# A change to a kernel

A Trainium2 kernel in raw Bass. Each change is traced through the code before it is run; then its result is given, and at the end why.

## The inputs

From the reference program:

~~~python
kernel_name = 'mk_xattn_ffn_d1_seqx_r8_98c636'
~~~

The reference program's inputs, by name, type and shape:

~~~text
x: float32 [4, 256, 128]
ctx_2048: float32 [4, 512, 256]
L0_xattn_Wq: float32 [128, 1024]
L0_xattn_Wkv: float32 [256, 2048]
L0_xattn_null_kv: float32 [2, 64]
L0_xattn_Wout: float32 [1024, 128]
L0_xattn_ln_scale: float32 [128]
L0_xattn_ln_bias: float32 [128]
L0_ffn_ln1_w: float32 [128]
L0_ffn_ln2_w: float32 [128]
L0_ffn_wq: float32 [128, 128]
L0_ffn_wk: float32 [128, 64]
L0_ffn_wv: float32 [128, 64]
L0_ffn_wo: float32 [128, 128]
L0_ffn_router_w: float32 [128, 8]
L0_ffn_w_gate: float32 [8, 128, 448]
L0_ffn_w_up: float32 [8, 128, 448]
L0_ffn_w_down: float32 [8, 448, 128]
~~~

## The kernel

This version passes the check below. Parts that the changes do not touch are left out, as marked.

~~~python
from contextlib import ExitStack
import concourse.bass as bass
from concourse import mybir
F32 = mybir.dt.float32
F32R = mybir.dt.float32r
BF16 = mybir.dt.bfloat16
U32 = mybir.dt.uint32
ALU = mybir.AluOpType
ACT = mybir.ActivationFunctionType
AX_X = mybir.AxisListType.X
P = 128
BANK = 512
# ... lines 13 to 15 left out
QT = N // P
# ... lines 17 to 23 left out
FH, KV, HD = 16, 8, 8
REP = FH // KV
F_SCALE = float(HD) ** -0.5
# ... lines 27 to 40 left out
        last = dve.bn_stats(stats[:, t, :], src(t))
# ... lines 42 to 44 left out
        last = dve.bn_aggr(mean_var[:, t, :], stats[:, t, :])
# ... lines 46 to 50 left out
def project(pe, k, b, u, out):
    kind, i, *t = UNITS[u % NU]
    if kind == "c":
        if i == 0:
            pe.wait_ge(k.ctx_in, (b + u // NU + 1) * 16)
        for t in range(KT):
            last = pe.transpose(out[:, t * P:(t + 1) * P], k.ctx_raw[:, t, i * P:(i + 1) * P], k.ident[:, :])
# ... lines 58 to 69 left out
def projected_heads(act, k, u, src, before):
# ... lines 71 to 73 left out
        last = act.activation(k.cT_hi[:, i, :], src[:, :], ACT.Copy)
    elif kind == "k":
        act.activation(k.keys[0:DH, 2 * i, :], src[0:DH, :], ACT.Copy)
        last = act.activation(k.keys[DH:P, 2 * i + 1, :], src[DH:P, :], ACT.Copy)
    else:
        last = act.activation(k.vals[:, t[0], i * (H // 2):(i + 1) * (H // 2), 0:DH],
                              src[:, :].rearrange("p (h d) -> p h d", d=DH), ACT.Copy)
    last.then_inc(k.proj_hi, 1)
def projected_tails(dve, k, u, src, before):
# ... lines 83 to 85 left out
        last = dve.tensor_tensor(k.cT_lo[:, i, :], src[:, :], f(k.cT_hi[:, i, :]), ALU.subtract)
    elif kind == "k":
        h = 2 * i
        dve.tensor_tensor(k.keys[DH:P, h, :], src[0:DH, :], f(k.keys[0:DH, h, :]), ALU.subtract)
        last = dve.tensor_tensor(k.keys[0:DH, h + 1, :], src[DH:P, :], f(k.keys[DH:P, h + 1, :]), ALU.subtract)
    else:
        v = k.vals[:, t[0], i * (H // 2):(i + 1) * (H // 2), :]
        last = dve.tensor_tensor(v[:, :, DH:2 * DH], src[:, :].rearrange("p (h d) -> p h d", d=DH),
                                 f(v[:, :, 0:DH]), ALU.subtract)
    last.then_inc(k.proj_lo, 1)
def load_and_split(nc, k, dram):
    with ExitStack() as ctx:
        def sb(name, shape, dt=F32):
            return ctx.enter_context(nc.sbuf_tensor(name, shape, dt))
# ... lines 100 to 130 left out
        def twice(ap):
            return ap.unsqueeze(2).broadcast_to([P, H, 2, DH])
        @block.sync
        def _(sp):
            sp.dma_start(k.x[:, :, :], in_tiles(dram["x"])).then_inc(x_in, 16)
            sp.dma_start(k.ident[:, :], dram["identity"]).then_inc(const_in, 16)
# ... lines 137 to 173 left out
        def _(pool):
# ... lines 175 to 178 left out
            pool.tensor_scalar(shifted[:, :], mean_var[:, :, 1], LN_EPS, 1.0, ALU.add, ALU.mult).then_inc(x_shifted, 1)
            pool.wait_ge(x_shifted, 1)
            pool.tensor_tensor(rstd[:, :], shifted[:, :], k.inv_root[:, :].broadcast_to([P, TT]), ALU.pow).then_inc(x_rstd, 1)
# ... lines 182 to 186 left out
        def _(dve):
# ... lines 188 to 202 left out
            dve.tensor_copy(diagonal, nv_col[:, :].broadcast_to([DH, H])).then_inc(diag_set, 1)
            dve.wait_ge(wq_in, 16)
            dve.tensor_tensor(nk_wq[:, :, :], wq_raw[:, :, :], nk_row[:, :].unsqueeze(1).broadcast_to([P, H, DH]),
                              ALU.mult).then_inc(w0_mul, 1)
            dve.wait_ge(w0_mul, 1)
            dve.tensor_reduce(w0[:, :], nk_wq[:, :, :], AX_X, ALU.add).then_inc(w0_ready, 1)
# ... lines 209 to 222 left out
        def _(pe):
# ... lines 224 to 237 left out
            for t in range(TT):
                last = pe.transpose(pT[t // 4][:, (t % 4) * P:(t % 4 + 1) * P], xn[:, t, :], k.ident[:, :])
# ... lines 240 to 255 left out
def cross_attention(nc, k, dram):
    with ExitStack() as ctx:
        def sb(name, shape, dt=F32):
            return ctx.enter_context(nc.sbuf_tensor(name, shape, dt))
# ... lines 260 to 265 left out
        neg_max, bias, d0, e0, row_sum, total, rinv = (
            sb(n, [P, H, QT]) for n in ("neg_max", "bias", "d0", "e0", "row_sum", "total", "rinv"))
# ... lines 268 to 281 left out
        t_ps, t_hi_s, t_lo_s = sem("t_ps"), sem("t_hi_s"), sem("t_lo_s")
# ... lines 283 to 288 left out
        def units(h, last_batch):
            return [(u, (q_whole, proj_bank)[i]) for i, u in enumerate(AT.get(h, ())) if u is not None and not (last_batch and u >= NU)]
        block = ctx.enter_context(nc.Block())
        def null_score(b, h, t, n=1):
            tiles = k.s0n[:, bass.ds((b + h // H) * QT + t, n), h % H:h % H + 1]
            return tiles.rearrange("p t h -> p (t h)")
        @block.sync
        def _(sp):
            context = dram["ctx_2048"].rearrange("b (t p) c -> p b t c", p=P)
            sp.dma_start(k.bias_row[:, :], dram["L0_xattn_ln_bias"].partition_broadcast(P)).then_inc(bias_in, 16)
            at = 0
            for name, heads in (("L0_ffn_wq", FH), ("L0_ffn_wk", KV), ("L0_ffn_wv", KV)):
                sp.dma_start(k.wqkv[:, at:at + heads, :], dram[name].rearrange("c (h d) -> c h d", d=HD)).then_inc(w_in, 16)
                at += heads
# ... lines 303 to 310 left out
            with sp.Fori(0, B - 1) as b:
                sp.wait_ge(k.proj_ps, b * NU + CT)
                sp.dma_start(k.ctx_raw[:, :, :], context[:, bass.ds(b + 1, 1), :, :].rearrange("p b t c -> p (b t) c")).then_inc(k.ctx_in, 16)
            sp.wait_ge(tables_in, 7 * 16)
        @block.tensor
        def _(pe):
            def unit(b, h, u, out):
                if out is q_whole:
                    pe.wait_ge(q_lo_s, b * H + h + 4)
                elif AT[h][0] is not None:
# ... lines 321 to 326 left out
            def project_q(b, h, last_batch):
                if h >= 1:
                    pe.wait_ge(q_lo_s, b * H + h)
                for u, out in units(h - 4, last_batch):
                    if out is q_whole:
                        pe.wait_ge(k.proj_lo, b * NU + u + 1)
                for i, (w, x) in enumerate(((k.wq_hi, k.xnT_hi), (k.wq_hi, k.xnT_lo), (k.wq_lo, k.xnT_hi))):
                    last = pe.matmul(q_bank, w[:, h % H, :, :].rearrange("p a d -> p (a d)"),
                                     x[:, bass.ts(b + h // H, N)], start=i == 0, stop=i == 2)
# ... lines 336 to 347 left out
            def transpose_probs(b, h):
                pe.wait_ge(p_norm_s, b * H * QT + QT * (h + 1))
                for half in range(2):
                    g = 2 * h + half
                    if h >= 1:
                        pe.wait_ge(t_lo_s, b * 2 * H + g - 1)
                    for j in range(2):
                        for t in range(QT):
                            kt = 2 * half + j
                            last = pe.transpose(t_bank[half][:, j * N + t * P:j * N + (t + 1) * P],
                                                p_norm[:, h % 2, t, kt * P:(kt + 1) * P], k.ident[:, :])
                    last.then_inc(t_ps, 1)
            def weighted_values(b, h):
                pe.wait_ge(t_lo_s, b * 2 * H + 2 * h + 2)
# ... lines 362 to 378 left out
            def null_probs(b, last_batch):
                pe.wait_ge(p0_batch_s, b + 1)
                pe.wait_ge(k.proj_lo, (b + 1) * NU + (0 if last_batch else 9))
                for t in range(QT):
                    last = pe.transpose(proj_bank[0:H, t * P:(t + 1) * P], p0_batch[:, t, :], k.ident[:, :])
# ... lines 384 to 389 left out
            def steps(b, which, last_batch=False):
                end = H if last_batch else which.stop + 4
                for h in which:
                    if 0 <= h < end:
                        transpose_probs(b, h)
                    if h == H + 1:
                        null_probs(b, last_batch)
                    for u, out in units(h, last_batch):
                        unit(b, h, u, out)
                    if 0 <= h - 1 < end:
                        weighted_values(b, h - 1)
                    if 0 <= h - 2 < end:
                        project_out(b, h - 2)
                    if h + 4 < end:
                        project_q(b, h + 4, last_batch)
                    if 0 <= h + 3 < end:
# ... lines 406 to 413 left out
        def _(act):
# ... lines 415 to 433 left out
            def probs_head(b, h, half):
                g = 2 * h + half
                act.wait_ge(t_ps, b * 2 * H + g + 1)
                if h >= 2:
                    act.wait_ge(o_ps, b * H + h - 1)
                act.activation(pT_hi[:, h % 2, 2 * half:2 * half + 2, :],
                               t_bank[half][:, :].rearrange("p (j n) -> p j n", j=2), ACT.Copy).then_inc(t_hi_s, 1)
            def steps(b, which, last_batch=False):
                end = H if last_batch else which.stop + 3
                for h in which:
                    if 0 <= h + 3 < end:
                        q_head(b, h + 3)
                    if 0 <= h < end:
                        probs_head(b, h, 0)
                        probs_head(b, h, 1)
# ... lines 449 to 451 left out
                    for u, src in units(h, last_batch):
                        if src is q_whole:
                            projected_heads(act, k, u, src, b * NU + u)
                    if 0 <= h + 2 < end:
                        exponential(b, h + 2, 0)
                        exponential(b, h + 2, 1)
                    for u, src in units(h, last_batch):
                        if src is proj_bank:
                            projected_heads(act, k, u, src, b * NU + u)
                    if 0 <= h + 2 < end:
                        null_exponential(b, h + 2)
                    if 0 <= h - 1 < end:
                        o_head(b, h - 1)
                    if h == H + 1:
                        act.wait_ge(y_ps, b + 1)
                        act.activation(k.yT[:, bass.ts(b, N)], y_bank[:, 0:N], ACT.Copy).then_inc(y_out, 1)
            act.sem_inc(y_out, 1)
# ... lines 469 to 473 left out
        def _(dve):
# ... lines 475 to 480 left out
            def maximum(b, h, t):
                dve.wait_ge(s_ps, b * H * QT + QT * h + t + 1)
                dve.tensor_reduce(neg_max[:, h % H, t:t + 1], s_bank[t][:, :], AX_X, ALU.max, negate=True).then_inc(max_s, 1)
            def shift(b, h, t):
                dve.wait_ge(max_s, b * H * QT + QT * h + t + 1)
                dve.scalar_tensor_tensor(bias[:, h % H, t:t + 1], neg_max[:, h % H, t:t + 1], X_SCALE, null_score(b, h, t),
                                         ALU.mult, ALU.min).then_inc(bias_s, 1)
            def inverse_sum(b, h):
                dve.wait_ge(total_s, b * H + h + 1)
                dve.reciprocal(rinv[:, h % H, :], total[:, h % H, :]).then_inc(rinv_s, 1)
# ... lines 491 to 496 left out
            def probs_tail(b, h, half):
                g = 2 * h + half
                dve.wait_ge(t_hi_s, b * 2 * H + g + 1)
                if h >= 2:
                    dve.wait_ge(o_ps, b * H + h - 1)
                dve.tensor_tensor(pT_lo[:, h % 2, 2 * half:2 * half + 2, :],
                                  t_bank[half][:, :].rearrange("p (j n) -> p j n", j=2),
                                  f(pT_hi[:, h % 2, 2 * half:2 * half + 2, :]), ALU.subtract).then_inc(t_lo_s, 1)
            def steps(b, which, last_batch=False):
                end = H if last_batch else which.stop + 3
                for h in which:
                    if 0 <= h + 2 < end:
                        maximum(b, h + 2, 0)
                    if 0 <= h + 3 < end:
                        q_tail(b, h + 3)
                    if 0 <= h + 2 < end:
# ... lines 513 to 515 left out
                    if 0 <= h < end:
                        probs_tail(b, h, 0)
                        probs_tail(b, h, 1)
                    if h == H - 1:
                        dve.wait_ge(p0_s, (b + 1) * H)
                        dve.tensor_copy(p0_batch[:, :, :], p0[:, bass.ts(b, QT), :]).then_inc(p0_batch_s, 1)
# ... lines 522 to 524 left out
                    for u, src in units(h, last_batch):
                        projected_tails(dve, k, u, src, b * NU + u)
                    if 0 <= h + 2 < end:
                        inverse_sum(b, h + 2)
                    if 0 <= h - 1 < end:
                        o_tail(b, h - 1)
            dve.sem_inc(p0_lo_s, 1)
# ... lines 532 to 536 left out
        def _(pool):
            def normalise_probs(b, h):
# ... lines 539 to 542 left out
                pool.tensor_tensor(total[:, h % H, :], row_sum[:, h % H, :], e0[:, h % H, :], ALU.add).then_inc(total_s, 1)
# ... lines 544 to 546 left out
                pool.tensor_tensor(p0[:, bass.ds((b + h // H) * QT, QT), h % H:h % H + 1].rearrange("p t h -> p (t h)"),
                                   e0[:, h % H, :], rinv[:, h % H, :], ALU.mult).then_inc(p0_s, 1)
                for t in range(QT):
                    pool.tensor_scalar(p_norm[:, h % 2, t, :], p_raw[:, h % 2, t, :], rinv[:, h % H, t:t + 1], 1.0,
                                       ALU.mult, ALU.mult).then_inc(p_norm_s, 1)
            pool.wait_ge(bias_in, 16)
            pool.tensor_tensor(k.x[:, :, :], k.x[:, :, :], over_tiles(k.bias_row), ALU.add)
            pool.wait_ge(w_in, 4 * 16)
            pool.tensor_tensor(k.wqkv[:, :, :], k.wqkv[:, :, :], k.ln1_col[:, :].unsqueeze(2).broadcast_to([P, FH + 2 * KV, HD]),
# ... lines 556 to 564 left out
    def sb(name, shape, dt=F32):
        return ctx.enter_context(nc.sbuf_tensor(name, shape, dt))
    def sem(name):
        return ctx.enter_context(nc.semaphore(name))
    def bank(name, shape=(P, BANK)):
        return ctx.enter_context(nc.psum_tensor(name, list(shape), F32))
    return sb, sem, bank
def over_tiles(row, tiles=TT):
    return row[:, :].unsqueeze(1).broadcast_to([P, tiles, D])
def residual_and_projections(nc, k, dram):
    with ExitStack() as ctx:
        sb, sem, bank = stage_helpers(nc, ctx)
# ... lines 577 to 582 left out
        turned = sb("turned", [P, TT, FH + KV, HD])
        pY = [bank(f"p_y{i}", (P, 4, D)) for i in range(2)]
        pH = [bank(f"p_h{i}") for i in range(2)]
        pQ = [bank(f"p_qkv{i}", (P, 2, FH + 2 * KV, HD)) for i in range(4)]
# ... lines 587 to 594 left out
        def rotate(engine, which, i, heads, dst):
            n = heads.stop - heads.start
            engine.wait_ge(qkv_s, 2 * i + 2)
            for par in range(QT):
                tiles = slice(4 * i + par, 4 * i + 4, QT)
                src, out = k.qkv[:, tiles, heads, :], turned[:, tiles, heads, :]
                sin_b = k.sin[:, par, :].unsqueeze(1).unsqueeze(1)
                for a, b in ((0, HD // 2), (HD // 2, 0)):
                    last = engine.tensor_tensor(out[:, :, :, a:a + HD // 2], src[:, :, :, b:b + HD // 2],
                                                sin_b[:, :, :, a:a + HD // 2].broadcast_to([P, 2, n, HD // 2]), ALU.mult)
            last.then_inc(turned_s[which], 1)
            engine.wait_ge(turned_s[which], i + 1)
            for par in range(QT):
                src = k.qkv[:, 4 * i + par:4 * i + 4:QT, heads, :]
                last = engine.tensor_tensor(src, src, k.cos[:, par, :].unsqueeze(1).unsqueeze(1).broadcast_to([P, 2, n, HD]), ALU.mult)
# ... lines 610 to 612 left out
            engine.tensor_tensor(dst[:, tiles, :, :], k.qkv[:, tiles, heads, :], turned[:, tiles, heads, :], ALU.add)
        @block.gpsimd
        def _(pool):
# ... lines 616 to 619 left out
                pool.wait_ge(pool_step, count[0])
            def inverse_root(dst, src, eps):
                link(pool.tensor_scalar(dst, src, eps, 1.0, ALU.add, ALU.mult))
                return pool.tensor_tensor(dst, dst, k.inv_root[:, :].broadcast_to([P, TT // 2]), ALU.pow)
            for i in range(2):
                t = slice(4 * i, 4 * i + 4)
                pool.wait_ge(y_var, 2 * i + 2)
                inverse_root(rstd_y[:, t], mv_y[:, t, 1], RMS_EPS).then_inc(y_rstd, 1)
            for i in range(2):
                t = slice(4 * i, 4 * i + 4)
                pool.wait_ge(x1_var, 2 * i + 2)
                link(inverse_root(rstd_x[:, t], mv_x[:, t, 1], LN_EPS))
                link(pool.tensor_tensor(square[:, t], rstd_x[:, t], rstd_x[:, t], ALU.mult))
                link(pool.tensor_tensor(var_z[:, t], square[:, t], mv_x[:, t, 1], ALU.mult))
                link(inverse_root(rms_z[:, t], var_z[:, t], RMS_EPS))
                pool.tensor_tensor(to_h[:, t], rms_z[:, t], rstd_x[:, t], ALU.mult).then_inc(to_h_s, 1)
            for t in range(TT):
                pool.tensor_scalar(k.z[:, t, :], k.x1[:, t, :], mv_x[:, t, 0:1], rstd_x[:, t:t + 1], ALU.subtract, ALU.mult)
            for i in range(2):
                rotate(pool, 1, i, slice(FH, FH + KV), k.rk)
        @block.scalar
        def _(act):
            for i in range(2):
                act.wait_ge(hT_ps, i + 1)
                act.activation(hT[:, i * BANK:(i + 1) * BANK], pH[i][:, :], ACT.Copy).then_inc(hT_s, 1)
            for i in range(4):
                act.wait_ge(qkv_ps, i + 1)
                act.activation(k.qkv[:, 2 * i:2 * i + 2, :, :], pQ[i][:, :, :, :], ACT.Copy).then_inc(qkv_s, 1)
        @block.tensor
        def _(pe):
            for t in range(TT):
                last = pe.transpose(pY[t // 4][:, t % 4, :], k.yT[:, t * P:(t + 1) * P], k.ident[:, :])
                if t % 4 == 3:
                    last.then_inc(y_ps, 1)
            for i in range(2):
                pe.wait_ge(h_s, i + 1)
                for t in half(i):
                    last = pe.transpose(pH[i][:, (t % 4) * P:(t % 4 + 1) * P], h[:, t, :], k.ident[:, :])
                last.then_inc(hT_ps, 1)
            for t in range(TT):
                if t % 4 == 0:
                    pe.wait_ge(hT_s, t // 4 + 1)
                last = pe.matmul(pQ[t // 2][:, t % 2, :, :], hT[:, t * P:(t + 1) * P], k.wqkv[:, :, :], start=True, stop=True)
                if t % 2:
                    last.then_inc(qkv_ps, 1)
        @block.vector
        def _(dve):
            for i in range(2):
                dve.wait_ge(y_ps, i + 1)
                token_stats(dve, half(i), lambda t: pY[i][:, t % 4, :], stats_y, mv_y, y_var, 2 * i + 2)
            for i in range(2):
                for t in half(i):
                    last = dve.scalar_tensor_tensor(yn[:, t, :], pY[i][:, t % 4, :], mv_y[:, t, 0:1], k.scale_row[:, :],
                                                    ALU.subtract, ALU.mult)
                last.then_inc(yn_s, 1)
                dve.wait_ge(yn_s, i + 1)
                dve.wait_ge(y_rstd, i + 1)
                for t in half(i):
                    last = dve.scalar_tensor_tensor(k.x1[:, t, :], yn[:, t, :], rstd_y[:, t:t + 1], k.x[:, t, :],
                                                    ALU.mult, ALU.add)
                last.then_inc(x1_s, 1)
                dve.wait_ge(x1_s, i + 1)
                token_stats(dve, half(i), lambda t: k.x1[:, t, :], stats_x, mv_x, x1_var, 2 * i + 2)
            for i in range(2):
                dve.wait_ge(to_h_s, i + 1)
                for t in half(i):
                    last = dve.tensor_scalar(h[:, t, :], k.x1[:, t, :], mv_x[:, t, 0:1], to_h[:, t:t + 1], ALU.subtract, ALU.mult)
                last.then_inc(h_s, 1)
            for i in range(2):
                rotate(dve, 0, i, slice(0, FH), k.rq)
def self_attention(nc, k, dram):
    with ExitStack() as ctx:
        sb, sem, bank = stage_helpers(nc, ctx)
        STACK = 4 * HD
        GROUPS = FH * STACK // P
        VW = 2 * HD + 1
        q_quad = sb("q_quad", [P, 2, QT, FH, 4, HD], F32R)
        k_quad = sb("k_quad", [P, 2, QT, FH, 4, HD], F32R)
        v_all, v_pair = sb("v_all", [P, TT, KV, VW], F32R), sb("v_pair", [P, QT, KV, VW], F32R)
        qT_all, kT_all = sb("qT_all", [P, GROUPS, TOK], F32R), sb("kT_all", [P, GROUPS, TOK], F32R)
# ... lines 700 to 715 stand in the diff
        s_ps, max_s, p_exp, t_ps, t_hi_s, t_lo_s, o_ps, o_s, g_ps, sum_s, ao_s = (
            sem(f"{n}4") for n in ("s_ps", "max_s", "p_exp", "t_ps", "t_hi_s", "t_lo_s", "o_ps", "o_s", "g_ps",
                                   "sum_s", "ao_s"))
        FIRST, BODY = range(-3, 2), range(2, KV + 2)
        block = ctx.enter_context(nc.Block())
        def keys1(ap):
            return ap.rearrange("p (j t n) -> p j t n", j=REP, t=QT)[:, :, 1, :]
        def diagonal(ap):
            return ap.rearrange("p (c n) -> p c n", n=P)[:, 0::QT + 1, :]
        def key_slot(b, a):
            return k_quad[:, b % 2, :, :, a, :].rearrange("p t (g r) d -> p (t g) r d", r=REP)
        def key_heads(b):
            return k.rk[:, b * QT:(b + 1) * QT, :, :].rearrange("p t g d -> p (t g) d").unsqueeze(2)\
                .broadcast_to([P, QT * KV, REP, HD])
        @block.sync
        def _(sp):
            sp.dma_start(mask_f[:, :], dram["causal"]).then_inc(mask_in, 16)
            fetch_pair(sp, k, dram, 0)
        @block.gpsimd
        def _(pool):
            ones = k.one[:, :]
            def group(b, g):
                for dst, src in ((qT, qT_all), (kT, kT_all)):
                    last = pool.tensor_tensor(dst[:, g, :], f(src[:, g, bass.ds(b * N, N)]), ones.broadcast_to([P, N]), ALU.mult)
                last.then_inc(group_s, 1)
            def values(b, half):
                heads = slice(half * KV // 2, (half + 1) * KV // 2)
                pool.tensor_tensor(v_pair[:, :, heads, :], f(v_all[:, bass.ds(b * QT, QT), heads, :]),
                                   ones.unsqueeze(2).unsqueeze(3).broadcast_to([P, QT, KV // 2, VW]), ALU.mult).then_inc(v_s, 1)
            pool.wait_ge(qT_all_s, 1)
            pool.wait_ge(kT_all_s, 1)
            for g in range(GROUPS):
                group(0, g)
            pool.wait_ge(v_lo_s, 1)
            for half in range(2):
                values(0, half)
            pool.wait_ge(qT_all_s, B)
            pool.wait_ge(kT_all_s, B)
            split_pair(pool, k, 0, 0)
            with pool.Fori(0, B - 1) as b:
                for g in range(GROUPS):
                    pool.wait_ge(s_ps, b * KV + 2 * g + 2)
                    group(b + 1, g)
                for half in range(2):
                    pool.wait_ge(o_ps, b * KV + (half + 1) * (KV // 2))
                    values(b + 1, half)
        @block.tensor
        def _(pe):
            def features_first(b, u):
                src = q_quad if u < 2 else k_quad
                pe.wait_ge(quad_lo, b + 1)
                if b >= 1:
                    pe.wait_ge(qT_all_s if u < 2 else kT_all_s, b)
                for i in range(2):
                    g = 2 * (u % 2) + i
                    for t in range(QT):
                        last = pe.transpose(s_bank[u][:, i * N + t * P:i * N + (t + 1) * P],
                                            f(src[:, b % 2, t, 4 * g:4 * g + 4, :, :]).rearrange("p h a d -> p (h a d)"),
                                            k.ident[:, :])
                last.then_inc(qkT_ps, 1)
            def scores(b, p):
                if p % 2 == 0:
                    pe.wait_ge(group_s, b * GROUPS + p // 2 + 1)
                if p >= 2:
                    pe.wait_ge(p_exp, b * KV + p - 1)
                group = p % KV // 2
                for j in range(REP):
                    r = STACK * ((REP * p + j) % 4)
                    out = s_bank[(p % 2) * REP + j]
                    for t in range(QT):
                        pe.matmul(out[:, t * N:(t + 1) * N], qT[r:r + STACK, group, t * P:(t + 1) * P],
                                  kT[r:r + STACK, group, :], start=t == 0, stop=False)
                for j in range(REP):
                    last = pe.matmul(diagonal(s_bank[(p % 2) * REP + j]), ident_b[:, :], mask[:, :], start=False, stop=True)
                last.then_inc(s_ps, 1)
            def transpose_probs(b, p):
# ... lines 792 to 799 stand in the diff
                                            k.ident[:, :])
# ... lines 801 to 809 stand in the diff
                pe.wait_ge(t_lo_s, b * 2 * KV + 2 * p + 2)
                if p >= 1:
                    pe.wait_ge(o_s, b * KV + p)
                for i, x in enumerate((pT_hi, pT_lo)):
                    pe.matmul(o_bank[0:VW, :], v_pair[:, 0, p % KV, :], x[:, p % 2, 0:KEYS0], start=i == 0, stop=False)
                for i, x in enumerate((pT_hi, pT_lo)):
# ... lines 816 to 847 stand in the diff
            pe.wait_ge(consts_s, 2)
            pe.wait_ge(kT_all_s, B)
            pe.wait_ge(qT_all_s, B)
            steps(0, FIRST)
            with pe.Fori(0, B - 1) as b:
                steps(b, BODY)
            steps(B - 1, BODY, True)
        @block.scalar
        def _(act):
            def quad_heads(b):
                if b >= 2:
                    act.wait_ge(qkT_ps, (b - 1) * 4)
                for a in (0, 2):
                    act.activation(q_quad[:, b % 2, :, :, a, :], k.rq[:, b * QT:(b + 1) * QT, :, :], ACT.Copy, scale=F_SCALE)
                for a in (0, 1):
                    last = act.activation(key_slot(b, a), key_heads(b), ACT.Copy)
                last.then_inc(quad_hi, 1)
            def queries_first(b):
                for i in range(2):
                    act.wait_ge(qkT_ps, b * 4 + i + 1)
                    last = act.activation(qT_all[:, 2 * i:2 * i + 2, b * N:(b + 1) * N],
                                          s_bank[i][:, :].rearrange("p (g n) -> p g n", g=2), ACT.Copy)
                last.then_inc(qT_all_s, 1)
            def exponentials(b, p):
                act.wait_ge(max_s, b * KV + p + 1)
                if p >= 4:
                    act.wait_ge(t_ps, b * 2 * KV + 2 * (p - 3))
                for j in range(REP):
                    for t in range(QT):
                        n = (t + 1) * P
                        last = act.activation(p_raw[:, p % 4, j, t, 0:n], s_bank[(p % 2) * REP + j][:, t * N:t * N + n], ACT.Exp,
                                              bias=neg_max[:, t, REP * (p % KV) + j:REP * (p % KV) + j + 1])
                last.then_inc(p_exp, 1)
            def probs_head(b, p):
                act.wait_ge(t_ps, b * 2 * KV + 2 * p + 1)
                if p >= 2:
                    act.wait_ge(o_ps, b * KV + p - 1)
                act.activation(pT_hi[:, p % 2, 0:KEYS0], a_bank[p % 2][:, :], ACT.Copy).then_inc(t_hi_s, 1)
                act.wait_ge(t_ps, b * 2 * KV + 2 * p + 2)
# ... lines 887 to 904 stand in the diff
            act.activation(v_all[:, :, :, 0:HD], k.qkv[:, :, FH + KV:, :], ACT.Copy)
            act.activation(v_all[:, :, :, 2 * HD], k.one[:, :].unsqueeze(2).broadcast_to([P, TT, KV]), ACT.Copy)\
                .then_inc(v_hi_s, 1)
            for b in range(B):
                if b + 1 < B:
                    quad_heads(b + 1)
                queries_first(b)
            act.wait_ge(mask_in, 16)
            act.activation(mask[:, :], mask_f[:, :], ACT.Copy).then_inc(consts_s, 1)
            act.activation(ident_b[:, :], k.ident[:, :], ACT.Copy).then_inc(consts_s, 1)
            steps(0, FIRST)
            with act.Fori(0, B - 1) as b:
                steps(b, BODY)
            steps(B - 1, BODY, True)
        @block.vector
        def _(dve):
            def quad_tails(b):
                dve.wait_ge(quad_hi, b + 1)
                for a in (1, 3):
                    dve.scalar_tensor_tensor(q_quad[:, b % 2, :, :, a, :].rearrange("p t h d -> p (t h) d"),
                                             k.rq[:, b * QT:(b + 1) * QT, :, :].rearrange("p t h d -> p (t h) d"), F_SCALE,
                                             f(q_quad[:, b % 2, :, :, 0, :]).rearrange("p t h d -> p (t h) d"),
                                             ALU.mult, ALU.subtract)
                for a in (2, 3):
                    last = dve.tensor_tensor(key_slot(b, a), key_heads(b), f(key_slot(b, 0)), ALU.subtract)
                last.then_inc(quad_lo, 1)
            def keys_first(b):
                for i in range(2):
                    dve.wait_ge(qkT_ps, b * 4 + i + 3)
                    last = dve.tensor_copy(kT_all[:, 2 * i:2 * i + 2, b * N:(b + 1) * N],
                                           s_bank[2 + i][:, :].rearrange("p (g n) -> p g n", g=2))
                last.then_inc(kT_all_s, 1)
            def maxima(b, p):
                dve.wait_ge(s_ps, b * KV + p + 1)
                for t in range(QT):
                    last = dve.tensor_reduce(neg_max[:, t, REP * (p % KV):REP * (p % KV) + REP],
                                             s_pair[p % 2][:, :, t * N:t * N + (t + 1) * P], AX_X, ALU.max, negate=True)
                last.then_inc(max_s, 1)
            def probs_tail(b, p):
                dve.wait_ge(t_hi_s, b * 2 * KV + 2 * p + 1)
                if p >= 2:
# ... lines 946 to 981 stand in the diff
            for b in range(B):
                if b + 1 < B:
                    quad_tails(b + 1)
                keys_first(b)
            steps(0, FIRST)
            with dve.Fori(0, B - 1) as b:
                steps(b, BODY)
            steps(B - 1, BODY, True)
def route(nc, k, dram):
    with ExitStack() as ctx:
        sb, sem, bank = stage_helpers(nc, ctx)
        aoT, h2T = sb("aoT", [P, TOK]), sb("h2T", [P, TOK])
        sq, h2 = sb("sq5", [P, TT, D]), sb("h2", [P, TT, D])
        sum_sq, mean_sq, rrms = sb("sum_sq5", [P, TT]), sb("mean_sq5", [P, TT]), sb("rrms5", [P, TT])
        logits, expd, probs, pick, pick2 = (sb(n, [P, TT, E]) for n in ("logits", "expd", "probs", "pick", "pick2"))
        top, top_at, top_at_f = sb("top", [P, TT, 8]), sb("top_at", [P, TT, 8], U32), sb("top_at_f", [P, TT, 2])
        lmax, lsum, lrec, tsum, trec = (sb(n, [P, TT]) for n in ("lmax", "lsum", "lrec", "tsum", "trec"))
        topn = sb("topn", [P, TT, 2])
        pT = [bank(f"p_aoT{i}") for i in range(2)]
        pA = [bank(f"p_att{i}", (P, 4, D)) for i in range(2)]
        pH = [bank(f"p_h2T{i}") for i in range(2)]
        pL = bank("p_logits", (P, TT, E))
        aoT_ps, aoT_s, att_ps, x2_s, sq_s, mean_s, rrms_s, h2_s, h2T_ps, h2T_s, h2T_hi_s, logit_ps, shifted_s, exp_s, step = (
            sem(f"{n}5") for n in ("aoT_ps", "aoT_s", "att_ps", "x2_s", "sq_s", "mean_s", "rrms_s", "h2_s", "h2T_ps", "h2T_s",
                                   "h2T_hi_s", "logit_ps", "shifted_s", "exp_s", "step"))
        block = ctx.enter_context(nc.Block())
        def half(i):
            return range(4 * i, 4 * i + 4)
        @block.tensor
        def _(pe):
            for i in range(2):
                for t in half(i):
                    last = pe.transpose(pT[i][:, (t % 4) * P:(t % 4 + 1) * P],
                                        k.ao[:, t, :, :].rearrange("p h d -> p (h d)"), k.ident[:, :])
                last.then_inc(aoT_ps, 1)
            for i in range(2):
                pe.wait_ge(aoT_s, i + 1)
                for t in half(i):
                    last = pe.matmul(pA[i][:, t % 4, :], aoT[:, t * P:(t + 1) * P], k.wo[:, :], start=True, stop=True)
                last.then_inc(att_ps, 1)
            for i in range(2):
                pe.wait_ge(h2_s, i + 1)
                for t in half(i):
                    last = pe.transpose(pH[i][:, (t % 4) * P:(t % 4 + 1) * P], h2[:, t, :], k.ident[:, :])
                last.then_inc(h2T_ps, 1)
            for i in range(2):
                pe.wait_ge(h2T_s, i + 1)
                for t in half(i):
                    last = pe.matmul(pL[:, t, :], h2T[:, t * P:(t + 1) * P], k.router[:, :], start=True, stop=True)
            last.then_inc(logit_ps, 1)
        @block.scalar
        def _(act):
            for i in range(2):
                act.wait_ge(aoT_ps, i + 1)
                act.activation(aoT[:, i * BANK:(i + 1) * BANK], pT[i][:, :], ACT.Copy).then_inc(aoT_s, 1)
            for i in range(2):
                act.wait_ge(x2_s, i + 1)
                for t in half(i):
                    last = act.activation(sq[:, t, :], k.x2[:, t, :], ACT.Square, accum_out=sum_sq[:, t:t + 1])
                last.then_inc(sq_s, 1)
            for i in range(2):
                act.wait_ge(h2T_ps, i + 1)
                act.activation(h2T[:, i * BANK:(i + 1) * BANK], pH[i][:, :], ACT.Copy).then_inc(h2T_s, 1)
            act.wait_ge(h2T_s, 2)
            for i in range(2):
                last = act.activation(k.h2T_hi[:, i * BANK:(i + 1) * BANK], h2T[:, i * BANK:(i + 1) * BANK], ACT.Copy)
                last.then_inc(h2T_hi_s, 1)
            act.wait_ge(shifted_s, 1)
            act.activation(expd[:, :, :], logits[:, :, :], ACT.Exp).then_inc(exp_s, 1)
        @block.gpsimd
        def _(pool):
            for i in range(2):
                t = slice(4 * i, 4 * i + 4)
                pool.wait_ge(sq_s, i + 1)
                pool.tensor_scalar(mean_sq[:, t], sum_sq[:, t], 1.0 / D, RMS_EPS, ALU.mult, ALU.add).then_inc(mean_s, 1)
                pool.wait_ge(mean_s, i + 1)
                pool.tensor_tensor(rrms[:, t], mean_sq[:, t], k.inv_root[:, :].broadcast_to([P, TT // 2]), ALU.pow).then_inc(rrms_s, 1)
        @block.vector
        def _(dve):
            count = [0]
# ... lines 1062 to 1065 left out
            for i in range(2):
                dve.wait_ge(att_ps, i + 1)
                dve.tensor_tensor(k.x2[:, 4 * i:4 * i + 4, :], k.z[:, 4 * i:4 * i + 4, :], pA[i][:, :, :], ALU.add).then_inc(x2_s, 1)
# ... lines 1069 to 1074 left out
            def wide(col, n=E):
                return col.unsqueeze(2).broadcast_to([P, TT, n])
            dve.wait_ge(logit_ps, 1)
            link(dve.tensor_reduce(lmax[:, :], pL[:, :, :], AX_X, ALU.max))
# ... lines 1079 to 1084 left out
            link(dve.tensor_reduce(lsum[:, :], expd[:, :, :], AX_X, ALU.add))
            link(dve.reciprocal(lrec[:, :], lsum[:, :]))
# ... lines 1087 to 1094 left out
            link(dve.tensor_tensor(tsum[:, :], top[:, :, 0], top[:, :, 1], ALU.add))
            link(dve.reciprocal(trec[:, :], tsum[:, :]))
            link(dve.tensor_tensor(topn[:, :, :], top[:, :, 0:2], wide(trec[:, :], 2), ALU.mult))
            ids = k.iota[:, :].unsqueeze(1).broadcast_to([P, TT, E])
# ... lines 1099 to 1101 left out
            link(dve.tensor_tensor(k.weights[:, :, :], pick[:, :, :], pick2[:, :, :], ALU.add))
def fetch_pair(sp, k, dram, g):
    for which, name in enumerate(("L0_ffn_w_gate", "L0_ffn_w_up")):
        sp.dma_start(k.gu_raw[:, which, :, :], dram[name][bass.ds(2 * g, 2), :, :].rearrange("e d m -> d e m"))\
            .then_inc(k.raw_in, 16)
    rows = dram["L0_ffn_w_down"].rearrange("(g e) m d -> g (e m) d", e=2)
    sp.dma_start(k.dn_raw[:, :, :], rows[bass.ds(g, 1), :, :].rearrange("g (s r) d -> r (g s) d", r=P)).then_inc(k.raw_in, 16)
def split_pair(pool, k, g, slot, free=None):
# ... lines 1110 to 1112 left out
    pool.tensor_tensor(k.dn_hi[:, slot, :, :], k.dn_raw[:, :, :], k.one[:, :].unsqueeze(2).broadcast_to([P, SLABS, D]),
# ... lines 1114 to 1121 left out
def experts(nc, k, dram, out):
    with ExitStack() as ctx:
        sb, sem, bank = stage_helpers(nc, ctx)
# ... lines 1125 to 1131 left out
        g_bank, u_bank = ([bank(f"{n}_bank{i}") for i in range(3)] for n in "gu")
        d_bank = [bank(f"d_bank{i}") for i in range(2)]
        w_bank = g_bank + u_bank
# ... lines 1135 to 1160 left out
        def _(pe):
            def weight_row(r):
# ... lines 1163 to 1165 left out
                for t in range(4):
                    last = pe.transpose(w_bank[r % 6][:, t * P:(t + 1) * P],
                                        wcol[:, e, 4 * c + t:4 * c + t + 1].broadcast_to([P, P]), k.ident[:, :])
                last.then_inc(w_ps, 1)
            def residual(c, x, first):
                for t in range(4):
                    last = pe.matmul(d_bank[c][:, t * P:(t + 1) * P], x[:, 4 * c + t, :], k.ident[:, :],
# ... lines 1173 to 1181 left out
            with pe.Fori(0, PAIRS // 2) as g:
                def gate_up(n):
# ... lines 1184 to 1187 left out
                    for which, out in ((0, g_bank[n % 3]), (1, u_bank[n % 3])):
# ... lines 1189 to 1207 left out
            for c in range(CH):
                pe.wait_ge(sumT_s[c], 1)
                for t in range(4):
                    last = pe.transpose(g_bank[c][:, t * P:(t + 1) * P], sumT[:, c * BANK + t * P:c * BANK + (t + 1) * P],
                                        k.ident[:, :])
                last.then_inc(out_ps, 1)
        @block.scalar
        def _(act):
# ... lines 1216 to 1219 left out
            with act.Fori(0, PAIRS // 2) as g:
                def silu(n):
# ... lines 1222 to 1224 left out
                    act.activation(gate[:, n % 2, :], g_bank[n % 3][:, :], ACT.Silu).then_inc(silu_s, 1)
# ... lines 1226 to 1238 left out
            act.activation(res[:, 0:4, :], g_bank[0][:, :].rearrange("p (t d) -> p t d", t=4), ACT.Copy).then_inc(res_s[0], 1)
        @block.vector
        def _(dve):
# ... lines 1242 to 1248 left out
            with dve.Fori(0, PAIRS // 2) as g:
                def weigh(n):
# ... lines 1251 to 1255 left out
                    for i, rows in ((0, slice(0, first)), (1, slice(first, P))):
                        if rows.stop > rows.start:
                            w = wide[rows, bass.ds(g * 4 + slot * 2 + i, 1), c * BANK:(c + 1) * BANK]
# ... lines 1259 to 1280 left out
            dve.tensor_copy(res[:, 4:8, :], g_bank[1][:, :].rearrange("p (t d) -> p t d", t=4)).then_inc(res_s[1], 1)
def build(nc, dram, out):
    k = Kernel()
    with ExitStack() as ctx:
        def sb(name, shape, dt=F32):
            return ctx.enter_context(nc.sbuf_tensor(name, shape, dt))
        k.x, k.ident = sb("x", [P, TT, D]), sb("ident", [P, P])
# ... lines 1288 to 1290 left out
        k.wqkv, k.ln1_col = sb("wqkv", [P, FH + 2 * KV, HD]), sb("ln1_col", [P, 1])
        k.cos, k.sin = sb("cos", [P, QT, HD]), sb("sin", [P, QT, HD])
# ... lines 1293 to 1311 left out
        k.rq, k.rk = sb("rq", [P, TT, FH, HD]), sb("rk", [P, TT, KV, HD])
        k.qkv = sb("qkv", [P, TT, FH + 2 * KV, HD])
        k.ao = sb("ao", [P, TT, FH, HD])
# ... lines 1315 to 1324 left out
def shape_constants():
    import numpy as np
    angle = np.arange(N, dtype=np.float32)[:, None] * (1.0 / 10000.0 ** (np.arange(0, HD, 2, dtype=np.float32) / HD)).astype(np.float32)
# ... lines 1328 to 1348 left out
~~~

## The check

Each version is built for the chip and then run in the instruction-level simulator with its race detector on. The run must end, and the outputs must be finite and agree with the reference within bounds. A version can fail by a data race, a semaphore race, a deadlock, NaN or inf, wrong values, a read of memory that it has not written, or a refusal by the build. The simulator fills memory that was never written with NaN and refuses most reads of bytes that still belong to an earlier tile.

## Change 1, to the kernel above

~~~diff
--- before.py
+++ after.py
@@ -700,16 +700,16 @@
         qT, kT = sb("qT", [P, GROUPS, N], F32R), sb("kT", [P, GROUPS, N], F32R)
         mask_f, mask = sb("mask_f", [P, 2 * P]), sb("mask", [P, 2 * P], BF16)
         ident_b = sb("ident_b", [P, P], BF16)
-        neg_max, rinv = sb("neg_max4", [P, QT, FH]), sb("rinv4", [P, QT, FH])
+        neg_max, rinv = sb("neg_max4", [P, QT, FH]), sb("rinv4", [P, QT * REP])
         p_raw = sb("p_raw4", [P, 4, REP, QT, N])
         KEYS0, KEYS1 = REP * N, REP * P
         pT_hi, pT_lo = sb("pT_hi4", [P, 2, KEYS0 + KEYS1], F32R), sb("pT_lo4", [P, 2, KEYS0 + KEYS1], F32R)
         oT = sb("oT", [VW, KV, REP, N])
-        ao_sum = sb("ao_sum", [P, QT, FH, HD])
+        ao_sum = sb("ao_sum", [P, QT * REP, HD])
         s_pair = [bank(f"s_pair{i}", (P, REP, BANK)) for i in range(2)]
         s_bank = [s[:, j, :] for s in s_pair for j in range(REP)]
         a_bank, b_bank, o_bank = [bank(f"a_bank{i}") for i in range(2)], bank("b_bank"), bank("o_bank4")
-        g_bank = a_bank
+        G = KEYS1
         mask_in, consts_s = sem("mask_in"), sem("consts_s")
         quad_hi, quad_lo, qkT_ps, qT_all_s, kT_all_s, v_hi_s, v_lo_s, group_s, v_s = (
             sem(n) for n in ("quad_hi", "quad_lo", "qkT_ps", "qT_all_s", "kT_all_s", "v_hi_s4", "v_lo_s4", "group_s", "v_s"))
@@ -792,8 +792,6 @@
                 pe.wait_ge(p_exp, b * KV + p + 1)
                 if p >= 2:
                     pe.wait_ge(t_lo_s, b * 2 * KV + 2 * (p - 1) - 1)
-                if p == KV + 1:
-                    pe.wait_ge(sum_s, b + 1)
                 for j in range(REP):
                     for t in range(QT):
                         last = pe.transpose(a_bank[p % 2][:, j * N + t * P:j * N + (t + 1) * P], p_raw[:, p % 4, j, t, 0:P],
@@ -801,9 +799,21 @@
                 last.then_inc(t_ps, 1)
                 if p >= 1:
                     pe.wait_ge(t_lo_s, b * 2 * KV + 2 * p)
+                if p >= 2:
+                    pe.wait_ge(o_s, b * KV + p - 1)
+                    tokens_first(b, p - 2)
                 for j in range(REP):
                     last = pe.transpose(b_bank[:, j * P:(j + 1) * P], p_raw[:, p % 4, j, 1, P:2 * P], k.ident[:, :])
                 last.then_inc(t_ps, 1)
+            def tokens_first(b, p):
+                for t in range(QT):
+                    for j in range(REP):
+                        out, tile = b_bank[:, G + (t * REP + j) * VW:G + (t * REP + j + 1) * VW], oT[:, p, j, t * P:(t + 1) * P]
+                        if t + j == 0:
+                            pe.matmul(out, tile, k.ident[0:VW, 0:VW], start=True, stop=True)
+                        else:
+                            last = pe.transpose(out, tile, k.ident[0:VW, 0:VW])
+                last.then_inc(g_ps, 1)
             def weighted_values(b, p):
                 if p % (KV // 2) == 0:
                     pe.wait_ge(v_s, b * 2 + p // (KV // 2) + 1)
@@ -816,32 +826,20 @@
                     last = pe.matmul(keys1(o_bank[0:VW, :]), v_pair[:, 1, p % KV, :], x[:, p % 2, KEYS0:],
                                      start=False, stop=i == 1)
                 last.then_inc(o_ps, 1)
-            def tokens_first(b, last_batch):
-                pe.wait_ge(o_s, (b + 1) * KV)
-                pe.wait_ge(t_lo_s, (b + 1) * 2 * KV + (0 if last_batch else 1))
-                for t in range(QT):
-                    for p in range(KV):
-                        for j in range(REP):
-                            at = (REP * p + j) * VW
-                            tile = oT[:, p, j, t * P:(t + 1) * P]
-                            if p + j + t == 0:
-                                pe.matmul(g_bank[t][:, at:at + VW], tile, k.ident[0:VW, 0:VW], start=True, stop=True)
-                            else:
-                                last = pe.transpose(g_bank[t][:, at:at + VW], tile, k.ident[0:VW, 0:VW])
-                last.then_inc(g_ps, 1)
             def steps(b, which, last_batch=False):
                 end = KV if last_batch else which.stop + 3
                 for p in which:
-                    if p == KV + 1:
-                        tokens_first(b, last_batch)
-                    elif 0 <= p < end:
+                    if 0 <= p < end:
                         transpose_probs(b, p)
+                    elif p >= end:
+                        pe.wait_ge(o_s, b * KV + p - 1)
+                        pe.wait_ge(t_lo_s, (b + 1) * 2 * KV)
+                        pe.wait_ge(sum_s, b * KV + p - 2)
+                        tokens_first(b, p - 2)
                     if 0 <= p - 1 < end:
                         weighted_values(b, p - 1)
                     if p + 3 < end:
                         scores(b, p + 3)
-                    if p == KV + 1 < end:
-                        transpose_probs(b, p)
             for b in range(B):
                 for u in range(4):
                     features_first(b, u)
@@ -887,18 +885,14 @@
                 act.activation(pT_hi[:, p % 2, KEYS0:], b_bank[:, 0:KEYS1], ACT.Copy).then_inc(t_hi_s, 1)
             def output_copy(b, p):
                 act.wait_ge(o_ps, b * KV + p + 1)
-                if p == KV:
-                    act.wait_ge(g_ps, b + 1)
                 act.activation(oT[:, p % KV, :, :].rearrange("p j n -> p (j n)"), o_bank[0:VW, :], ACT.Copy).then_inc(o_s, 1)
             def steps(b, which, last_batch=False):
                 end = KV if last_batch else which.stop + 2
                 for p in which:
-                    if 0 <= p < end and p != KV + 1:
+                    if 0 <= p < end:
                         probs_head(b, p)
                     if 0 <= p + 2 < end:
                         exponentials(b, p + 2)
-                    if p == KV + 1 < end:
-                        probs_head(b, p)
                     if 0 <= p - 1 < end and p % 2:
                         output_copy(b, p - 1)
             quad_heads(0)
@@ -946,36 +940,43 @@
                     dve.wait_ge(o_ps, b * KV + p - 1)
                 dve.tensor_tensor(pT_lo[:, p % 2, 0:KEYS0], a_bank[p % 2][:, :], f(pT_hi[:, p % 2, 0:KEYS0]), ALU.subtract)\
                     .then_inc(t_lo_s, 1)
+            def probs_tail_1(b, p):
                 dve.wait_ge(t_hi_s, b * 2 * KV + 2 * p + 2)
                 dve.tensor_tensor(pT_lo[:, p % 2, KEYS0:], b_bank[:, 0:KEYS1], f(pT_hi[:, p % 2, KEYS0:]), ALU.subtract)\
                     .then_inc(t_lo_s, 1)
             def output_copy(b, p):
                 dve.wait_ge(o_ps, b * KV + p + 1)
                 dve.tensor_copy(oT[:, p % KV, :, :].rearrange("p j n -> p (j n)"), o_bank[0:VW, :]).then_inc(o_s, 1)
-            def attention_out(b):
-                dve.wait_ge(g_ps, b + 1)
-                for t in range(QT):
-                    out = g_bank[t][:, 0:FH * VW].rearrange("p (h c) -> p h c", c=VW)
-                    dve.tensor_reduce(ao_sum[:, t, :, :], out[:, :, 0:2 * HD].rearrange("p h (a d) -> p h d a", a=2), AX_X, ALU.add)
-                    last = dve.reciprocal(rinv[:, t, :], out[:, :, 2 * HD])
-                last.then_inc(sum_s, 1)
-                dve.wait_ge(sum_s, b + 1)
-                dve.tensor_tensor(k.ao[:, bass.ds(b * QT, QT), :, :].rearrange("p t h d -> p (t h) d"),
-                                  ao_sum[:, :, :, :].rearrange("p t h d -> p (t h) d"),
-                                  rinv[:, :, :].rearrange("p t h -> p (t h)").unsqueeze(2).broadcast_to([P, QT * FH, HD]),
+            def attention_sums(b, p, alone):
+                if not alone:
+                    dve.wait_ge(t_hi_s, b * 2 * KV + 2 * (p + 2) + 2)
+                dve.wait_ge(g_ps, b * KV + p + 1)
+                dve.wait_ge(ao_s, b * KV + p + 1)
+                out = b_bank[:, G:G + QT * REP * VW].rearrange("p (h c) -> p h c", c=VW)
+                dve.tensor_reduce(ao_sum[:, :, :], out[:, :, 0:2 * HD].rearrange("p h (a d) -> p h d a", a=2), AX_X, ALU.add)
+                dve.reciprocal(rinv[:, :], out[:, :, 2 * HD]).then_inc(sum_s, 1)
+            def attention_out(b, p):
+                dve.wait_ge(sum_s, b * KV + p + 1)
+                dve.tensor_tensor(k.ao[:, bass.ds(b * QT, QT), REP * p:REP * (p + 1), :],
+                                  ao_sum[:, :, :].rearrange("p (t h) d -> p t h d", t=QT),
+                                  rinv[:, :].rearrange("p (t h) -> p t h", t=QT).unsqueeze(3).broadcast_to([P, QT, REP, HD]),
                                   ALU.mult).then_inc(ao_s, 1)
-                dve.wait_ge(ao_s, b + 1)
             def steps(b, which, last_batch=False):
                 end = KV if last_batch else which.stop + 2
                 for p in which:
                     if 0 <= p + 2 < end:
                         maxima(b, p + 2)
-                    if p == KV + 1:
-                        attention_out(b)
                     if 0 <= p < end:
                         probs_tail(b, p)
+                    if 0 <= p - 2:
+                        attention_sums(b, p - 2, p >= end)
+                    if 0 <= p < end:
+                        probs_tail_1(b, p)
+                    if 0 <= p - 2:
+                        attention_out(b, p - 2)
                     if 0 <= p - 1 < end and p % 2 == 0:
                         output_copy(b, p - 1)
+            dve.sem_inc(ao_s, 1)
             quad_tails(0)
             dve.wait_ge(v_hi_s, 1)
             dve.tensor_tensor(v_all[:, :, :, HD:2 * HD], k.qkv[:, :, FH + KV:, :], f(v_all[:, :, :, 0:HD]), ALU.subtract).then_inc(v_lo_s, 1)
~~~

### Trace

1. The diff, hunk by hunk.
 - Allocation: `rinv` becomes [P, QT*REP] and `ao_sum` becomes [P, QT*REP, HD]. `g_bank` goes and `G = KEYS1` arrives.
 - PE `transpose_probs`: the `sum_s` wait at `p == KV + 1` goes. `tokens_first(b, p - 2)` with an `o_s` wait goes between the a_bank and b_bank transposes.
 - PE `tokens_first`: one p per call, written to `b_bank` from column G. `g_ps` now counts per p.
 - PE `steps`: the last batch gets its own waits on `o_s`, `t_lo_s` and `sum_s`.
 - ACT: the `g_ps` wait before `oT` is rewritten goes, and `probs_head` loses its special place at KV+1.
 - DVE: `probs_tail` is split. `attention_sums` and `attention_out` run per p, and `ao_s` starts from a `sem_inc`.

2. Sizes. `t_bank` holds two blocks of N in a 512-column bank, so N = 256 and QT = 2. Then KV = 8, REP = 2, VW = 17, KEYS1 = G = 256. Blocks t*REP+j run 0..3, so token columns are 256 to 323. Probabilities use 0 to 255. All lie in one 2 KiB bank, and the two ranges are disjoint. SBUF shrinks.

3. Operands. `tile` is oT [17, 128] and identity is [17, 17], giving out [128, 17], the same forms as the removed code. The reduce input is [P, 4, 8, 2] and its output [P, 4, 8]. The reciprocal is [P, 4]. `attention_out` multiplies [P, 2, 2, 8] operands with three free dimensions, the rank `rotate` uses on the same engine. Each DVE instruction has at most one PSUM input, within the Trainium skill's PSUM rule.

4. Trip coverage. FIRST is -3..1, so no `p >= 2` body runs. BODY is 2..9, so tokens, sums and outs run for p-2 = 0..7 in every batch. In a non-last batch PE `end` is 13 and DVE `end` is 12, so the `elif p >= end` and `alone` branches stay off. In the last batch `end` is 8, so p = 8 and 9 take those branches for tokens 6 and 7.

5. Can PE write tokens while DVE still reads the previous ones in `b_bank`? Before tokens_first(p-2) the code has `pe.wait_ge(t_lo_s, b * 2 * KV + 2 * p)`. That value is reached by `probs_tail_1(p-1)`, which DVE issues after `attention_sums(p-3)` in the same step. The PSUM page of the Trainium skill gives VectorE a strict FIFO queue. At p = 5 the value is 10: tail_1(4) comes after sums(2). Across a batch, (b+1, p=2) needs 16(b+1)+4, which is tail_1(b, 9), after sums(b, 7). ACT's read of `b_bank` precedes that tail through `t_hi_s`. Ordered.

6. Can DVE's sums collide with ACT or PE on `b_bank`? The skill states that two engines on one bank and quadrant collide even at disjoint columns. `attention_sums(b, p-2, False)` waits for `t_hi_s` at 2*p+2, which is ACT's copy of b_bank for p. That copy waited for `t_ps` 2p+2, raised by the last b_bank transpose, issued after the tokens; matmuls complete in program order. PE's next write to the bank waits for tail_1(p), later on DVE. The bank is therefore held by one engine at a time.

7. Does the start=True matmul hurt anything in `b_bank`? Per the skill it clears written bits, not data. No accumulation is open there: weighted values use `o_bank`, scores use `s_bank`. The following b_bank transposes touch columns 0 to 255 only, so the token data stays.

8. `oT` read before write. `pe.wait_ge(o_s, b * KV + p - 1)` at p = 2 asks 8b+1, which is copy 0. At p = 9 it asks 8b+8, which is copy 7. Increments come from ACT for even copies and DVE for odd ones. Can they arrive out of order? weighted_values(p) waits `o_s >= b*KV+p` before raising `o_ps` for the next copy, so they are serial, and copy p-1 cannot yet have run because its matmuls follow on PE.

9. `oT` reuse with the `g_ps` wait gone. Copy 8 overwrites slot 0. It waits `o_ps >= 8b+9`, raised by weighted_values(8) in PE step 9, long after tokens_first(b, 0) on that queue. The same holds for each slot, eight steps apart. Closed by PE program order.

10. `a_bank` without `sum_s`. Tokens no longer use it. The remaining wait at p is t_lo_s 2(p-1)-1, the first tail of p-2, which last read that bank. The dropped wait had only the old sums to protect.

11. DVE scratch. `dve.sem_inc(ao_s, 1)` gives 1; sums for (b, p) wait 8b+p+1, which is one plus all earlier outs, so overwriting `ao_sum` and `rinv` follows their last read. `attention_out` waits `sum_s` 8b+p+1, raised by the reciprocal, behind the reduce in FIFO order. Only DVE raises either semaphore, so no other increment can satisfy a wait.

12. Does a cycle appear? PE step p waits for copy p-2, done in step p-1 on ACT (odd step) or DVE (even step). ACT step p-1 needs maxima(p+1), needing scores(p+1), issued in PE step p-2. DVE step p-1 needs g_ps for p-3, from PE step p-1. In step p, DVE waits for ACT's second head, which waits for PE's b_bank transposes; those need only t_lo 2p from step p-1. No wait points forward. ACT's moved probs_head(9) needs t_ps from PE step 9, which needs p_exp 10, raised in ACT step 7.

13. Last batch. PE p = 8: copy 6 (ACT step 7), t_lo_s 16(b+1) (DVE step 7), sum_s 8b+6 (sums 5, DVE step 7). DVE step 8: sums 6, out 6, then copy 7 after weighted_values(7) in PE step 8. PE p = 9: o_s 8b+8 and sum_s 8b+7 are both met by DVE step 8. Sums 7 then follow g_ps 8b+8. It ends.

14. Values. Block t*REP+j becomes `ao` tile b*QT+t, head REP*p+j, matching the old head index. Column 16 still feeds the reciprocal. The closing `ao_s` wait is gone; `k.ao` is read by PE in `route`, another Block. `rotate` likewise ends with an uncounted write to `dst` that ACT of the next stage reads as `k.rq` with no counting wait, so the stage boundary orders these writes.

15. Weighing: no fault is met. The riskiest new access is PE writing tokens into `b_bank`, shared with ACT and DVE. The `t_lo_s` wait at 2*p closes it on the PE side, and the `t_hi_s` wait in `attention_sums` on the DVE side. The forecast is that the version passes.

Verdict before the run: it passes the check (chance of passing: 91 in 100).

### Result

The version passed the check.

## Why change 1 passed

A near version failed with a data race:

~~~text
PsumBankConflict: PSUM bank conflict (core 0): Activation READ(b_bank) and the earlier PE WRITE(b_bank) both use PSUM bank 6, partitions 0-31, and nothing orders them: the earlier instruction is PE instruction #2276 and engine Activation is only synchronized with PE instructions through #2272.
Prior Instruction I-5179 :  PE Matmult out=[dt.float32@b_bank_set+307:[[512, 128], [1, 17]]] in=[dt.float32@ident_set:[[128, 17], [1, 17]], dt.float32@oT_set+384:[[4096, 17], [1, 128]]] start_tensor_calc=True stop_tensor_calc=True is_transpose=True tile_size=(32, 128) tile_position=(0, 0)  update:S[g_ps4]++1
[cut]
~~~

From that version to this one:

~~~diff
--- before.py
+++ after.py
@@ -802,15 +802,13 @@
                 if p >= 2:
                     pe.wait_ge(o_s, b * KV + p - 1)
+                    tokens_first(b, p - 2)
                 for j in range(REP):
                     last = pe.transpose(b_bank[:, j * P:(j + 1) * P], p_raw[:, p % 4, j, 1, P:2 * P], k.ident[:, :])
                 last.then_inc(t_ps, 1)
-            def tokens_first(b, p, alone):
-                if alone:
-                    pe.wait_ge(o_s, b * KV + p + 1)
-                    pe.wait_ge(sum_s, b * KV + p)
+            def tokens_first(b, p):
                 for t in range(QT):
                     for j in range(REP):
                         out, tile = b_bank[:, G + (t * REP + j) * VW:G + (t * REP + j + 1) * VW], oT[:, p, j, t * P:(t + 1) * P]
-                        if alone and t + j == 0:
+                        if t + j == 0:
                             pe.matmul(out, tile, k.ident[0:VW, 0:VW], start=True, stop=True)
                         else:
@@ -834,6 +832,9 @@
                     if 0 <= p < end:
                         transpose_probs(b, p)
-                    if 0 <= p - 2:
-                        tokens_first(b, p - 2, p >= end)
+                    elif p >= end:
+                        pe.wait_ge(o_s, b * KV + p - 1)
+                        pe.wait_ge(t_lo_s, (b + 1) * 2 * KV)
+                        pe.wait_ge(sum_s, b * KV + p - 2)
+                        tokens_first(b, p - 2)
                     if 0 <= p - 1 < end:
                         weighted_values(b, p - 1)
~~~

The weakest place is `b_bank`: PE writes p's probabilities and the tokens of p-2 there, ACT copies the first part, and DVE reads both. The PSUM page of the Trainium skill says that two engines on one bank and quadrant collide even at disjoint columns, so ACT's copy and the tokens need an order too.

In this version `tokens_first(b, p - 2)` stands before the `b_bank` transposes, whose `last.then_inc(t_ps, 1)` releases ACT. Matmuls complete in program order, so ACT's wait covers the tokens.

The near version called it from `steps`, after `transpose_probs` had raised `t_ps`. The message fits. Output offset 307 is 256 + 3·17, the fourth token block; `oT_set+384` is p = 0, j = 1, t = 1. ACT is synchronized through #2272 and the token write is #2276, four later, so #2272 is likely the last `b_bank` transpose.

On the other side, `pe.wait_ge(t_lo_s, b * 2 * KV + 2 * p)` keeps the tokens behind DVE's earlier sums, and the `t_hi_s` wait in `attention_sums` keeps DVE behind ACT's copy. In the last two steps, without new probabilities, the `o_s`, `t_lo_s` and `sum_s` waits of the `elif` do this.

On a chip. No chip run of this version is shown, and a pass in the simulator leaves that open.

The trace in hindsight. The forecast was right. Step 6 decided it: the `t_ps` increment is "issued after the tokens", the exact order that the near version lacked.

Step 9: "eight steps apart" is wrong for the two events it compares: `tokens_first(b, 0)` is in PE step 2 and `weighted_values(8)` in step 9, seven apart.

Step 12: "those need only t_lo 2p" is wrong: the `b_bank` transposes also stand behind the waits on `p_exp`, on `t_lo_s` at 2(p-1)-1 and on `o_s` at p-1. None of these points forward, so the conclusion stands.

Step 14's "the stage boundary orders these writes" is an inference from separate Blocks, with no printed line for it. The pass settles that doubt for the checker only.

To carry over. When a new PE write is moved into a PSUM bank and quadrant that another engine already reads, check for each read that the write is issued before the instruction whose increment releases that read, or waits until that read has finished, even where the columns are disjoint.
